# A change to a kernel

A Trainium2 kernel in Tile for eight cores. Each change is traced through the code before it is run; then its result is given, and at the end why.

## The inputs

From the reference program:

~~~python
kernel_name = 'mk_xattn_seq_d1_seqx_r2_51e4e8'
~~~

The reference program's inputs, by name, type and shape, before any split over the cores:

~~~text
x: bfloat16 [4, 2048, 640]
ctx_768: bfloat16 [4, 154, 384]
L0_xattn_Wq: bfloat16 [640, 640]
L0_xattn_Wk: bfloat16 [384, 640]
L0_xattn_Wv: bfloat16 [384, 640]
L0_xattn_Wq_ca: bfloat16 [4, 640]
L0_xattn_Wk_ca: bfloat16 [384, 640]
L0_xattn_Wv_ca: bfloat16 [384, 640]
L0_xattn_Wout: bfloat16 [640, 640]
L0_xattn_b_out: bfloat16 [640]
~~~

## The kernel

This version passes the check below.

~~~python
import ml_dtypes
import numpy as np
from concourse import mybir, bass
from concourse.libnrt import PhysicalAddress, get_dma_mask_from_physical, logical_to_physical_core_id
BATCH = ("core_a", "core_b")
F32 = mybir.dt.float32
BF = mybir.dt.bfloat16
ALU = mybir.AluOpType
AX = mybir.AxisListType
ACTF = mybir.ActivationFunctionType
H, NH, D, SK, CAD, S = 640, 8, 80, 150, 384, 2048
SC = float(1.0 / np.sqrt(80.0))
CQ = 193
PAIRS = [(j, h) for j in range(5) for h in range(NH) if max(128 * j, D * h) < min(128 * j + 128, D * h + D)]
JH = [[h for (jj, h) in PAIRS if jj == j] for j in range(5)]
JOFF = [PAIRS.index((j, JH[j][0])) for j in range(5)]
def input_shard_spec():
    return {"x": (BATCH, None, None), "ctx_768": (BATCH, None, None)}
def _consts():
    p = np.arange(128)
    m = np.zeros((128, 5, 8), np.float32)
    for j in range(5):
        for h in range(8):
            v = 128 * j + p - D * h
            m[:, j, h] = (v >= 0) & (v < D)
    mask2 = np.stack([((p // 4) % 8) == h for h in range(8)], 1).astype(np.float32)
    sel = np.zeros((128, 128), np.float32)
    for t in range(4):
        sel[t] = (p % 4) == t
    cb = np.concatenate([np.eye(128, dtype=np.float32), sel, m.reshape(128, 40), mask2], 1).astype(ml_dtypes.bfloat16)
    idx = np.linspace(0, CAD - 1, S).astype(np.int64)
    e = np.zeros((2, 98, 1024), np.float32)
    for half in range(2):
        for t in range(1024):
            w = t // 512
            c = idx[1024 * half + t] - 191 * half - 95 * w
            e[half, c, t] = 1.0
    return cb, e.astype(ml_dtypes.bfloat16)
def kernel(tc, ins, outs):
    nc = tc.nc
    out = outs[0]
    x, ctx = ins["x"], ins["ctx_768"]
    W = {k: ins["L0_xattn_" + k][:] if k == "b_out" else ins["L0_xattn_" + k][:, :] for k in ("Wq", "Wk", "Wv", "Wq_ca", "Wk_ca", "Wv_ca", "Wout", "b_out")}
    cb, e = _consts()
    grp = np.repeat(np.eye(32, dtype=np.float32), 4, axis=0)
    id_d = nc.inline_tensor(np.concatenate([np.eye(128, dtype=np.float32), grp], 1), name="const_i")
    cb_d = nc.inline_tensor(cb, name="const_b")
    e_d = nc.inline_tensor(e, name="const_e")
    pid = nc.sync.partition_id()
    half = nc.sync.snap(pid % 2)
    big = tc.sbuf_pool(name="big", bufs=1)
    work = tc.sbuf_pool(name="work", bufs=2)
    psA = tc.psum_pool(name="psA", bufs=2)
    psB = tc.psum_pool(name="psB", bufs=3)
    psU = tc.psum_pool(name="psU", bufs=1)
    with big as bp, work as wp, psA as pa, psB as pb, psU as pu:
        T = lambda shape, dt, name: bp.tile(shape, dt, name=name)
        NT = 8
        y = [T([128, H], BF, f"y{i}") for i in range(NT)]
        EN = mybir.EngineType
        early = tc.sbuf_pool(name="early", bufs=1)
        ep = early.__enter__()
        T2 = lambda shape, dt, name: ep.tile(shape, dt, name=name)
        ctx1 = T2([128, CAD], BF, "ctx1")
        ctx2 = T2([26, CAD], BF, "ctx2")
        can = T2([4, CAD], BF, "can")
        wqca = T2([4, H], BF, "wqca")
        cbt = T([128, cb.shape[1]], BF, "cbt")
        et = T([98, 1024], BF, "et")
        xT = T2([128, 5, 1024], BF, "xT")
        wq = T2([128, 5, H], BF, "wq")
        wqT = T2([128, 5, H], BF, "wqT")
        wk = T2([128, 3, 320], BF, "wk")
        wv = T2([128, 3, 320], BF, "wv")
        wkca = T2([128, 3, H], BF, "wkca")
        wvca = T2([128, 3, 320], BF, "wvca")
        wo = T([128, 5, H], BF, "wo")
        xb = T([128, NT, H], BF, "xb")
        bb = T([128, H], BF, "bb")
        wz = T2([128, 512], BF, "wz")
        mine, far = half * 320, 320 - half * 320
        def wload(t, w):
            nc.sync.dma_start(out=t[:], in_=w.rearrange("(k p) f -> p k f", p=128))
        def wcols(t, w, c0, n0=0):
            nc.sync.dma_start(out=t[:, :, n0:n0 + 320], in_=w[:, bass.ds(c0, 320)].rearrange("(k p) f -> p k f", p=128))
        tok0 = [half * 1024, half * 1024 + 512]
        def xtload(g):
            nc.sync.dma_start_transpose(out=xT[:, :, 512 * g:512 * g + 512], in_=x[0, bass.ds(tok0[g], 512), :])
        manual = tc.manual_schedule(engines={EN.PE, EN.Activation, EN.DVE, EN.Pool, EN.SP})
        manual.__enter__()
        idf_t = T([128, 160], F32, "idf")
        idf = idf_t[:, 0:128]
        nc.scalar.dma_start(out=cbt[:], in_=cb_d[:, :])
        nc.scalar.dma_start(out=wqca[:], in_=W["Wq_ca"])
        nc.scalar.dma_start(out=can[:], in_=ctx[0, 150:154, :])
        xtload(0)
        nc.scalar.dma_start(out=ctx1[:], in_=ctx[0, 0:128, :])
        nc.scalar.dma_start(out=ctx2[:], in_=ctx[0, 128:154, :])
        wcols(wq, W["Wq"], mine)
        wcols(wq, W["Wq"], far, 320)
        halfv = nc.vector.snap(nc.vector.partition_id() % 2)
        xtload(1)
        nc.sync.dma_start_transpose(out=wqT[:], in_=W["Wq"])
        wload(wkca, W["Wk_ca"])
        wcols(wk, W["Wk"], mine)
        wcols(wvca, W["Wv_ca"], mine)
        wcols(wv, W["Wv"], mine)
        nc.sync.dma_start(out=et[:], in_=e_d[bass.ds(half, 1), :, :].squeeze(0))
        nc.sync.dma_start(out=idf_t[:], in_=id_d[:, :])
        mask1 = cbt[:, 256:296].rearrange("p (j h) -> p j h", h=8)
        mask2 = cbt[:, 296:304]
        idb = cbt[:, 0:128]
        sel = cbt[0:4, 128:256]
        bank = lambda dt=F32, nm="pb": pb.tile([128, 512 if dt == F32 else 1024], dt, name="pb")
        nc.vector.memset(wz[:], 0.0)
        dummy = wp.tile([128, 1], F32, name="dummy")
        nc.scalar.activation(dummy[:], wz[:, 0:1], ACTF.Exp)
        encT = T2([128, 3, 288], BF, "encT")
        caT = T2([128, 3, 160], BF, "caT")
        xbt = T2([128, 16, 8, 32], BF, "xbt")
        vz = T([128, 10, 160], BF, "vz")
        pp = [T([128, 8, 160], BF, f"pp{i}") for i in range(2)]
        nc.gpsimd.memset(encT[:, :, 144:160], 0.0)
        nc.gpsimd.memset(caT[:], 0.0)
        nc.gpsimd.memset(xbt[:, 0:8], 0.0)
        nc.gpsimd.memset(xbt[:, 0:8, :, 24:25], 1.0)
        nc.gpsimd.memset(vz[:, 0:5], 0.0)
        for t in pp:
            nc.gpsimd.memset(t[:, :, 150:160], 0.0)
        ps = bank()
        for i in range(5):
            nc.tensor.matmul(ps[:], wz[:, 0:128], wz[:], start=True, stop=True)
        ps = bank(BF)
        for j in range(5):
            nc.tensor.transpose(ps[:, 4 * j:4 * j + 4], wqca[:, 128 * j:128 * j + 128], idb[0:4, 0:4])
        wbd = T2([128, 5, 8, 4], BF, "wbd")
        nc.vector.tensor_tensor(
            wbd[:], ps[:, 0:20].rearrange("p (j t) -> p j t", t=4).unsqueeze(2).to_broadcast([128, 5, 8, 4]),
            mask1.unsqueeze(3).to_broadcast([128, 5, 8, 4]), ALU.mult)
        ps = bank()
        nc.tensor.matmul(ps[:, 0:CAD], sel, can[:], start=True, stop=True)
        psca = ps
        cabd = T2([128, 8, CQ], BF, "cabd")
        def cabuild(h0, h1):
            nc.vector.tensor_tensor(
                cabd[:, h0:h1], psca[:, bass.ds(halfv * 191, CQ)].unsqueeze(1).to_broadcast([128, h1 - h0, CQ]),
                mask2[:, h0:h1].unsqueeze(2).to_broadcast([128, h1 - h0, CQ]), ALU.mult)
        cabd2 = cabd[:].rearrange("p h c -> p (h c)")
        mu = T([128, 1], F32, "mu")
        fence = T([128, 2], BF, "fence")
        kp = T([128, 4, 128], BF, "kp")
        kraw = T2([128, 2, 128], F32, "kraw")
        kfar = T2([128, 2, 128], F32, "kfar")
        qT = T([128, 5, 1024], BF, "qT")
        pca = {}
        def enctr():
            ps = bank(BF)
            ps3 = ps[:, 0:480].rearrange("p (k c) -> p k c", c=160)
            for k in range(3):
                nc.tensor.transpose(ps3[:, k, 0:128], ctx1[:, 128 * k:128 * k + 128], idb)
                nc.tensor.transpose(ps3[:, k, 128:154], ctx2[:, 128 * k:128 * k + 128], idb[0:26, 0:26])
            nc.vector.tensor_copy(encT[:, :, 0:150], ps3[:, :, 0:150])
            nc.vector.tensor_copy(caT[:, :, 150:154], ps3[:, :, 150:154])
            nc.vector.tensor_copy(encT[:, :, 160:288], encT[:, :, 0:128])
        def kprime(g):
            ps = bank()
            for k in range(5):
                for q in range(4):
                    nc.tensor.matmul(ps[32 * q:32 * q + 32, 0:128], wbd[:, k].rearrange("p h t -> p (h t)"),
                                     xT[:, k, 512 * g + 128 * q:512 * g + 128 * q + 128],
                                     start=(k == 0), stop=(k == 4), skip_group_check=True)
            if g == 0:
                for k in range(5):
                    for q in range(4):
                        nc.tensor.matmul(ps[32 * q:32 * q + 32, 128:129], wbd[:, k].rearrange("p h t -> p (h t)"),
                                         xT[:, k, 0:1], start=False, stop=(k == 4), skip_group_check=True)
                nc.vector.tensor_scalar(kp[:, g, :], ps[:, 0:128], ps[:, 128:129], SC, op0=ALU.subtract, op1=ALU.mult)
                nc.vector.tensor_copy(mu[:], ps[:, 128:129])
            else:
                nc.vector.tensor_scalar(kp[:, g, :], ps[:, 0:128], mu[:], SC, op0=ALU.subtract, op1=ALU.mult)
            nc.vector.tensor_copy(kraw[:, g, :], ps[:, 0:128])
        def kprime_far():
            nc.vector.tensor_scalar(kp[:, 2:4, :], kfar[:], mu[:], SC, op0=ALU.subtract, op1=ALU.mult)
        def quad(g, hp):
            if hp == 0:
                pca[g] = ep.tile([128, 4, 8 * CQ], BF, name="pca", bufs=3)
            t = pca[g]
            ss = [pa.tile([128, 2, 512], F32, name="s") for _ in range(2)]
            for q in range(4):
                nc.tensor.matmul(ss[q // 2][:, q % 2, 0:2 * CQ], kp[32 * q:32 * q + 32, g, :],
                                 cabd2[32 * q:32 * q + 32, 2 * CQ * hp:2 * CQ * hp + 2 * CQ], start=True, stop=True)
            for a in range(2):
                nc.scalar.activation(t[:, 2 * a:2 * a + 2, 2 * CQ * hp:2 * CQ * hp + 2 * CQ], ss[a][:, :, 0:2 * CQ], ACTF.Exp)
        held = {}
        def qproj(g, m, eng=None, k0=0, k1=5):
            if k0 == 0:
                held[g, m] = bank()
            ps = held[g, m]
            for k in range(k0, k1):
                nc.tensor.matmul(ps[:], wq[:, k, 128 * m:128 * m + 128], xT[:, k, 512 * g:512 * g + 512],
                                 start=(k == 0), stop=(k == 4))
            if k1 < 5:
                return
            if eng is None:
                nc.vector.tensor_copy(qT[:, m, 512 * g:512 * g + 512], ps[:])
            else:
                nc.scalar.copy(qT[:, m, 512 * g:512 * g + 512], ps[:])
        u = pu.tile([128, 512], F32, name="u")
        def xbproj(g):
            for a in range(2):
                ps = bank()
                p4 = ps[:].rearrange("p (t h x) -> p t h x", t=2, h=8)
                for t in range(2):
                    kt = 4 * g + 2 * a + t
                    for j in range(5):
                        n = len(JH[j])
                        nc.tensor.matmul(p4[:, t, JH[j][0]:JH[j][0] + n, 0:24], xT[:, j, 128 * kt:128 * kt + 128],
                                         bbk[:, JOFF[j]:JOFF[j] + n, :],
                                         start=(t == 0 and j == 0), stop=(j == 4), skip_group_check=True)
                nc.vector.tensor_copy(xbt[:, 4 * g + 2 * a:4 * g + 2 * a + 2, :, 0:24], p4[:, :, :, 0:24])
        def capv(g):
            for q in range(4):
                kt = 4 * g + q
                for h in range(8):
                    r = 32 * (h % 4)
                    nc.tensor.matmul(u[r:r + 32, CQ * (h // 4):CQ * (h // 4) + CQ], xbt[:, kt, h, :],
                                     pca[g][:, q, CQ * h:CQ * h + CQ],
                                     start=(kt == 0 and h < 4), stop=(kt == 15), skip_group_check=True)
        qd = tc.dram_tile([H, 512], BF, name="qd")
        qh = T([80, 8, 1024], BF, "qh")
        kh = T([80, 8, SK], BF, "kh")
        kT = T2([128, 3, SK], BF, "kT")
        def qmap():
            nc.sync.dma_start(out=qd[:, :].rearrange("(j p) t -> p j t", p=128), in_=qT[:, :, 0:512])
            nc.sync.dma_start(out=qh[:, :, 0:512], in_=qd[:, :].rearrange("(h d) t -> d h t", d=80))
        def remap(dst, src, j, heads):
            for h in heads:
                lo, hi = max(128 * j, D * h), min(128 * j + 128, D * h + D)
                nc.sync.dma_start(out=dst(h)[lo - D * h:hi - D * h], in_=src(j)[lo - 128 * j:hi - 128 * j])
        def qmap1(j):
            remap(lambda h: qh[:, h, 512:1024], lambda j: qT[:, j, 512:1024], j, JH[j])
        def kproj():
            ps = bank()
            for j in range(3):
                m = 128 if j < 2 else 64
                for k in range(3):
                    nc.tensor.matmul(ps[0:m, SK * j:SK * j + SK], wk[:, k, 128 * j:128 * j + m], encT[:, k, 0:SK],
                                     start=(j == 0 and k == 0), stop=(k == 2), skip_group_check=True)
            nc.vector.tensor_scalar_mul(kT[:, 0:2, :].rearrange("p j c -> p (j c)"), ps[:, 0:2 * SK], SC)
            nc.vector.tensor_scalar_mul(kT[0:64, 2, :], ps[0:64, 2 * SK:3 * SK], SC)
            for j in range(3):
                remap(lambda h: kh[:, h, :], lambda j: kT[:, j, :], j, [h for h in JH[j] if h < 4])
        k2 = T([128, 5, 4], F32, "k2")
        k2d = T([128, 5, 3], F32, "k2d")
        k2b = T([128, 5, 8, 3], BF, "k2b")
        bbk = T([128, 12, 24], BF, "bbk")
        def k2proj():
            ps = bank()
            pk = ps[:, 0:20].rearrange("p (j t) -> p j t", t=4)
            for j in range(5):
                for k in range(3):
                    nc.tensor.matmul(pk[:, j, :], wkca[:, k, 128 * j:128 * j + 128], caT[:, k, 150:154],
                                     start=(j == 0 and k == 0), stop=(k == 2), skip_group_check=True)
            nc.vector.tensor_scalar_mul(k2[:], pk, SC)
            nc.vector.tensor_tensor(k2d[:], k2[:, :, 0:3], k2[:, :, 3:4].to_broadcast([128, 5, 3]), ALU.subtract)
            nc.vector.tensor_tensor(k2b[:], k2d[:].unsqueeze(2).to_broadcast([128, 5, 8, 3]),
                                    mask1.unsqueeze(3).to_broadcast([128, 5, 8, 3]), ALU.mult)
        def bproj():
            ps = bank()
            pbm = ps[:, 0:120].rearrange("p (j x) -> p j x", x=24)
            for jo in range(5):
                for j in range(5):
                    nc.tensor.matmul(pbm[:, jo, :], wqT[:, j, 128 * jo:128 * jo + 128], k2b[:, j].rearrange("p h t -> p (h t)"),
                                     start=(jo == 0 and j == 0), stop=(j == 4), skip_group_check=True)
            for j in range(5):
                n = len(JH[j])
                nc.vector.tensor_tensor(
                    bbk[:, JOFF[j]:JOFF[j] + n, :], pbm[:, j, :].unsqueeze(1).to_broadcast([128, n, 24]),
                    mask1[:, j, JH[j][0]:JH[j][0] + n].unsqueeze(2).to_broadcast([128, n, 24]), ALU.mult)
        VC = [sorted({(128 * c) // 160, (128 * c + 127) // 160}) for c in range(10)]
        def vproj(cs, eng):
            ps = bank()
            off, cps = 0, []
            for c in cs:
                n = 80 * len(VC[c])
                st = (128 * c) % 160
                h0 = VC[c][0]
                for k in range(3):
                    nc.tensor.matmul(ps[:, off:off + n], encT[:, k, st:st + 128], wv[:, k, 80 * h0:80 * h0 + n],
                                     start=(c == cs[0] and k == 0), stop=(k == 2), skip_group_check=True)
                split = 160 - st if st else 128
                for i, h in enumerate(VC[c]):
                    lo, hi = (0, min(split, 128)) if i == 0 else (split, 128)
                    r = lo
                    while r < hi:
                        step = min(hi - r, {0: 128, 32: 32, 64: 64, 96: 32}[r])
                        cps.append((r, step, c, 80 * i, off + 80 * i))
                        r += step
                off += n
            for r, step, c, o, po in cps:
                if eng == "act":
                    nc.scalar.copy(vz[r:r + step, c, o:o + 80], ps[r:r + step, po:po + 80])
                else:
                    nc.vector.tensor_copy(vz[r:r + step, c, o:o + 80], ps[r:r + step, po:po + 80])
        v2 = T([128, 4, 80], BF, "v2")
        def v2proj():
            ps = bank()
            for k in range(3):
                nc.tensor.matmul(ps[:, 0:320], caT[:, k, 26:154], wvca[:, k, :], start=(k == 0), stop=(k == 2))
            nc.vector.tensor_copy(v2[96:128].rearrange("p h d -> p (h d)"), ps[96:128, 0:320])
        def v2place():
            for h in range(4):
                c, r = divmod(160 * h + 150, 128)
                nc.sync.dma_start(out=vz[r:r + 4, c, 0:80], in_=v2[124:128, h, :])
        def warm(n):
            ps = bank()
            for i in range(n):
                nc.tensor.matmul(ps[:], wz[:, 0:128], wz[:], start=True, stop=True)
        p2e = T([128, NT, 8, 4], F32, "p2e")
        s4 = T([98, 2, 8, 4], F32, "s4")
        nc.vector.memset(s4[:], 0.0)
        def expand(w):
            ps = bank()
            for i in range(4):
                nc.tensor.matmul(ps[:, 32 * i:32 * i + 32], et[:, 512 * w + 128 * i:512 * w + 128 * i + 128], p2[:, w, :],
                                 start=(i == 0), stop=True, skip_group_check=True)
            p3 = ps[:, 0:128].rearrange("p (i x) -> p i x", x=32)
            for a in range(2):
                o = halfv * 16 if a == 0 else 16 - halfv * 16
                nc.vector.tensor_copy(p2e[:, 4 * w:4 * w + 4, 4 * a:4 * a + 4, :].rearrange("p i h t -> p i (h t)"), p3[:, :, bass.ds(o, 16)])
        st = {}
        def score(i, a, now=True):
            tk = slice(128 * i, 128 * i + 128)
            if a == 0:
                st[i] = dict(nm=wp.tile([128, 8], F32, name="nm"), l=wp.tile([128, 8], F32, name="l"), rl=wp.tile([128, 8], F32, name="rl"),
                             PT=wp.tile([128, 10, 128], BF, name="PT"), O=wp.tile([128, 8, 80], BF, name="O"), OT=wp.tile([128, 5, 128], BF, name="OT"))
            nm, l = st[i]["nm"], st[i]["l"]
            s = pa.tile([128, 2, 512], F32, name="s")
            for k in range(4):
                nc.tensor.matmul(s[:, k // 2, SK * (k % 2):SK * (k % 2) + SK], qh[:, 4 * a + k, tk], kh[:, 4 * a + k, :],
                                 start=(k % 2 == 0), stop=(k % 2 == 1), skip_group_check=True)
            st[i][a] = s
            if now:
                rowmax(i, a)
        def rowmax(i, a):
            nc.vector.tensor_reduce(st[i]["nm"][:, 4 * a:4 * a + 4], st[i][a][:, :, 0:300].rearrange("p b (h k) -> p b h k", k=SK),
                                    AX.X, ALU.max, negate=True)
        def expo(i, a):
            P, nm, l, s = pp[i % 2], st[i]["nm"], st[i]["l"], st[i][a]
            for k in range(4):
                h = 4 * a + k
                nc.scalar.activation(P[:, h, 0:SK], s[:, k // 2, SK * (k % 2):SK * (k % 2) + SK], ACTF.Exp,
                                     bias=nm[:, h:h + 1], accum_out=l[:, h:h + 1])
        def pca_(i, a):
            P, l = pp[i % 2], st[i]["l"]
            hs = slice(4 * a, 4 * a + 4)
            nc.gpsimd.tensor_tensor(P[:, hs, 150:154], p2e[:, i, hs, :], l[:, hs].unsqueeze(2).to_broadcast([128, 4, 4]), ALU.mult)
        def xbadd(i):
            nc.gpsimd.tensor_tensor(xb[:, i, :], xb[:, i, :], bb[:], ALU.add)
        def ptr(i, a):
            PT = st[i]["PT"]
            Pf = pp[i % 2][:].rearrange("p h k -> p (h k)")
            ps = bank(BF)
            for c in range(5):
                cc_ = 5 * a + c
                nc.tensor.transpose(ps[:, 128 * c:128 * c + 128], Pf[:, 128 * cc_:128 * cc_ + 128], idb)
            if a:
                nc.vector.reciprocal(st[i]["rl"][:], st[i]["l"][:])
                nc.vector.tensor_copy(PT[:, 5:10, :].rearrange("p c t -> p (c t)"), ps[:, 0:640])
            else:
                nc.scalar.copy(PT[:, 0:5, :].rearrange("p c t -> p (c t)"), ps[:, 0:640])
        def pv(i, a):
            PT, O, rl, l = st[i]["PT"], st[i]["O"], st[i]["rl"], st[i]["l"]
            ps = bank()
            for c in range(5 * a, 5 * a + 5):
                n = 80 * len(VC[c])
                o = 80 * (VC[c][0] - 4 * a)
                nc.tensor.matmul(ps[:, o:o + n], PT[:, c, :], vz[:, c, 0:n], start=(c == 5 * a), stop=(c == 5 * a + 4), skip_group_check=True)
            nc.vector.tensor_tensor(O[:, 4 * a:4 * a + 4, :], ps[:, 0:320].rearrange("p (h d) -> p h d", d=80),
                                    rl[:, 4 * a:4 * a + 4].unsqueeze(2).to_broadcast([128, 4, 80]), ALU.mult)
        def otr(i):
            O, OT = st[i]["O"], st[i]["OT"]
            Of = O[:].rearrange("p h d -> p (h d)")
            ps, p2_ = bank(BF), pu.tile([128, 1024], BF, name="u")
            for j in range(5):
                o = p2_[:, 128 * (j - 3):128 * (j - 3) + 128] if j >= 3 else ps[:, 128 * j:128 * j + 128]
                nc.tensor.transpose(o, Of[:, 128 * j:128 * j + 128], idb)
            nc.vector.tensor_copy(OT[:, 0:3, :].rearrange("p c t -> p (c t)"), ps[:, 0:384])
            nc.scalar.copy(OT[:, 3:5, :].rearrange("p c t -> p (c t)"), p2_[:, 0:256])
        def wout(i, a):
            OT = st[i]["OT"]
            ps = pu.tile([128, 512], F32, name="u") if a else bank()
            for j in range(5):
                nc.tensor.matmul(ps[:, 0:320], OT[:, j, :], wo[:, j, 320 * a:320 * a + 320], start=(j == 0), stop=(j == 4))
            nc.vector.tensor_tensor(y[i][:, 320 * a:320 * a + 320], ps[:, 0:320], xb[:, i, 320 * a:320 * a + 320], ALU.add)
        LIMIT = 60.0
        camax = T2([128, 1], F32, "camax")
        kmax = T2([128, 1], F32, "kmax")
        okf = T2([1, 2], F32, "okf")
        oki = T2([1, 1], mybir.dt.int32, "oki")
        def guard():
            nc.vector.tensor_reduce(kmax[:], kp[:].rearrange("p g k -> p (g k)"), AX.X, ALU.max, apply_absolute_value=True)
            nc.vector.tensor_tensor(kmax[:], kmax[:], camax[:], ALU.mult)
        def guard2():
            ps = bank()
            nc.tensor.matmul(ps[0:1, 0:32], kmax[:], idf_t[:, 128:160], start=True, stop=True)
            nc.vector.tensor_reduce(okf[:, 0:1], ps[0:1, 0:32], AX.X, ALU.max)
            nc.vector.tensor_scalar(oki[:], okf[:, 0:1], LIMIT, None, op0=ALU.is_le)
        mx4 = T2([98, 4], F32, "mx4")
        mx1 = T2([98, 1], F32, "mx1")
        nmB = T2([98, 2, 128], BF, "nmB")
        pex = T2([128, CQ], BF, "pex")
        cah = T2([128, CQ], BF, "cah")
        kpg = T2([128, 128], BF, "kpg")
        xbh = T2([128, 4, 32], BF, "xbh")
        def exact(tp):
            tph = tp[0:98, :].rearrange("p (w h x) -> p w h x", w=2, h=8)
            with tc.For_i(0, 8) as h:
                nc.vector.tensor_copy(cah[:], cabd[:, bass.ds(h, 1), :].squeeze(1))
                for w in range(2):
                    for q in range(4):
                        ps = bank()
                        nc.tensor.matmul(ps[0:98, :], cah[32 * q:32 * q + 32, 95 * w:95 * w + 98],
                                         kp[32 * q:32 * q + 32].rearrange("p g k -> p (g k)"), start=True, stop=True)
                        nc.vector.tensor_reduce(mx4[:, q:q + 1], ps[0:98, :], AX.X, ALU.max)
                    nc.vector.tensor_reduce(mx1[:], mx4[:], AX.X, ALU.max, negate=True)
                    nc.vector.tensor_copy(nmB[:, w, :], mx1[:].to_broadcast([98, 128]))
                acc = bank()
                nc.tensor.matmul(acc[0:98, 0:64], wz[:, 0:98], wz[:, 0:64], start=True, stop=False, skip_group_check=True)
                with tc.For_i(0, 4) as g:
                    nc.vector.tensor_copy(kpg[:], kp[:, bass.ds(g, 1), :].squeeze(1))
                    nc.vector.tensor_copy(xbh[:], xbt[:, bass.ds(g * 4, 4), bass.ds(h, 1), :].squeeze(2))
                    for q in range(4):
                        ps = bank()
                        nc.tensor.matmul(ps[:, 0:CQ], kpg[32 * q:32 * q + 32, :], cah[32 * q:32 * q + 32, :],
                                         start=True, stop=False, skip_group_check=True)
                        nc.tensor.matmul(ps[:, 0:98], nmB[:, 0, :], idb[0:98, 0:98], start=False, stop=False, skip_group_check=True)
                        nc.tensor.matmul(ps[:, 98:CQ], nmB[:, 1, :], idb[0:98, 3:98], start=False, stop=True, skip_group_check=True)
                        nc.scalar.activation(pex[:], ps[:, 0:CQ], ACTF.Exp)
                        for w in range(2):
                            nc.tensor.matmul(acc[0:98, 32 * w:32 * w + 32], pex[:, 95 * w:95 * w + 98], xbh[:, q, :],
                                             start=False, stop=False, skip_group_check=True)
                nc.vector.tensor_copy(tph[:, :, bass.ds(h, 1), :].squeeze(2), acc[0:98, 0:64].rearrange("p (w x) -> p w x", w=2))
        cabuild(0, 2)
        warm(2)
        kprime(0)
        warm(1)
        quad(0, 0)
        cabuild(2, 4)
        cabuild(4, 6)
        cabuild(6, 8)
        nc.vector.tensor_reduce(camax[:], psca[:, 0:CAD], AX.X, ALU.max, apply_absolute_value=True)
        enctr()
        qproj(0, 0, None, 0, 3)
        quad(0, 1)
        qproj(0, 0, None, 3, 5)
        qproj(0, 1, None, 0, 3)
        quad(0, 2)
        qproj(0, 1, None, 3, 5)
        qproj(0, 2, None, 0, 3)
        quad(0, 3)
        kprime(1)
        nc.gpsimd.tensor_copy(fence[:, 0:1], xT[:, 4, 1023:1024])
        nc.gpsimd.tensor_copy(fence[:, 1:2], wqT[:, 4, 639:640])
        with tc.collective(replica_groups=[list(range(8))], shared_outs=[kfar[:], xbt[:, 8:16], kh[:, 4:8, :], vz[:, 5:10, :]],
                           sems=4, stream="swap") as cx:
            def swap(dst, src, sem):
                for arm in tc.SwitchCoreId([EN.Pool], n=512):
                    rank = arm.logical % 8
                    tgt = logical_to_physical_core_id(arm.logical - rank + (rank ^ 1), arm.node_id_4, trn_type="TRN2")
                    pa_ = PhysicalAddress.from_phys(tgt)
                    cx.remote_dma(dst, src, remote_sem=sem, pid=pa_.pnc, routing_id=pa_.rid,
                                  dma_engine_mask=get_dma_mask_from_physical(arm.pa.phys, tgt))
            swap(kfar[:], kraw[:], cx.sems[0])
            cx.wait_inc(cx.sems[0], 16, acquire=[kfar[:]])
            qproj(0, 2, None, 3, 5)
            quad(1, 0)
            qproj(0, 3)
            quad(1, 1)
            qproj(0, 4)
            qmap()
            quad(1, 2)
            k2proj()
            kproj()
            quad(1, 3)
            kprime_far()
            bproj()
            vproj((3, 4), "dve")
            quad(2, 0)
            xbproj(0)
            v2proj()
            quad(2, 1)
            xbproj(1)
            swap(kh[:, 4:8, :], kh[:, 0:4, :], cx.sems[2])
            swap(xbt[:, 8:16], xbt[:, 0:8], cx.sems[1])
            vproj((0, 1, 2), "dve")
            v2place()
            quad(2, 2)
            guard()
            capv(0)
            quad(2, 3)
            swap(vz[:, 5:10, :], vz[:, 0:5, :], cx.sems[3])
            cx.wait_inc(cx.sems[1], 16, acquire=[xbt[:, 8:16]])
            cx.wait_inc(cx.sems[2], 16, acquire=[kh[:, 4:8, :]])
            cx.wait_inc(cx.sems[3], 16, acquire=[vz[:, 5:10, :]])
            qproj(1, 0)
            qmap1(0)
            nc.sync.dma_start(out=xb[:], in_=x[0, bass.ds(half * 1024, 1024), :].rearrange("(t p) f -> p t f", p=128))
            nc.sync.dma_start(out=bb[:], in_=W["b_out"].partition_broadcast(128))
            nc.sync.dma_start(out=wo[:, 0:2, :], in_=W["Wout"][bass.ds(mine, 256), :].rearrange("(k p) f -> p k f", p=128))
            nc.sync.dma_start(out=wo[0:64, 2, :], in_=W["Wout"][bass.ds(mine + 256, 64), :])
            nc.sync.dma_start(out=wo[64:128, 2, :], in_=W["Wout"][bass.ds(far, 64), :])
            nc.sync.dma_start(out=wo[:, 3:5, :], in_=W["Wout"][bass.ds(far + 64, 256), :].rearrange("(k p) f -> p k f", p=128))
            quad(3, 0)
            guard2()
            capv(1)
            quad(3, 1)
            qproj(1, 1)
            qmap1(1)
            ok = nc.values_load(oki[:], engines=[EN.PE, EN.Activation, EN.DVE, EN.Pool, EN.SP], skip_runtime_bounds_check_because="0/1 flag, only compared")
            quad(3, 2)
            qproj(1, 2)
            qmap1(2)
            xbadd(0)
            xbadd(1)
            quad(3, 3)
            capv(2)
        score(0, 0)
        capv(3)
        us = T2([128, 2, 2, 98], F32, "us")
        rl2 = T([98, 2, 8], F32, "rl2")
        prod = T2([98, 2, 8, 24], F32, "prod")
        m2 = T([98, 2, 8], F32, "m2")
        e4 = T([98, 2, 8, 4], F32, "e4")
        l2 = T([98, 2, 8], F32, "l2")
        p2 = T([98, 2, 32], BF, "p2")
        tp = pu.tile([128, 512], F32, name="u")
        tv = tp[0:98, :].rearrange("p (w h x) -> p w h x", w=2, h=8)
        def soft1(w):
            nc.vector.reciprocal(rl2[:, w], tv[:, w, :, 24])
            nc.vector.tensor_tensor(prod[:, w], tv[:, w, :, 0:24], rl2[:, w].unsqueeze(2).to_broadcast([98, 8, 24]), ALU.mult)
            nc.vector.tensor_reduce(s4[:, w, :, 0:3], prod[:, w].rearrange("p h (y t) -> p y t h", t=3), AX.X, ALU.add)
            nc.vector.tensor_reduce(m2[:, w], s4[:, w], AX.X, ALU.max)
            nc.vector.tensor_tensor(e4[:, w], s4[:, w], m2[:, w].unsqueeze(2).to_broadcast([98, 8, 4]), ALU.subtract)
        def soft2(w):
            nc.scalar.activation(e4[:, w], e4[:, w], ACTF.Exp)
        def soft3(w):
            nc.vector.tensor_reduce(l2[:, w], e4[:, w], AX.X, ALU.add)
            nc.vector.reciprocal(l2[:, w], l2[:, w])
            nc.vector.tensor_tensor(p2[:, w].rearrange("p (h t) -> p h t", t=4), e4[:, w], l2[:, w].unsqueeze(2).to_broadcast([98, 8, 4]), ALU.mult)
        uw = u[:, 0:2 * CQ].rearrange("p (a c) -> p a c", a=2)
        for w in range(2):
            nc.scalar.copy(us[:, w], uw[:, :, 95 * w:95 * w + 98])
        expo(0, 0)
        score(0, 1)
        for w in range(2):
            for a in range(2):
                nc.tensor.transpose(tp[0:98, 256 * w + 128 * a:256 * w + 128 * a + 128], us[:, w, a, :], idf)
        with tc.If(ok >= 1, preferred_fallthrough_block=False) as safe:
            pass
        with safe.Else():
            exact(tp)
        soft1(0)
        qproj(1, 3, "act")
        qmap1(3)
        soft2(0)
        expo(0, 1)
        soft3(0)
        score(1, 0, False)
        qproj(1, 4, None, 0, 3)
        expand(0)
        qproj(1, 4, None, 3, 5)
        qmap1(4)
        pca_(0, 0)
        pca_(0, 1)
        rowmax(1, 0)
        ptr(0, 0)
        ptr(0, 1)
        expo(1, 0)
        pca_(1, 0)
        score(1, 1)
        soft1(1)
        soft2(1)
        expo(1, 1)
        pca_(1, 1)
        pv(0, 0)
        pv(0, 1)
        soft3(1)
        expand(1)
        early.__exit__(None, None, None)
        late = tc.sbuf_pool(name="late", bufs=1)
        lp = late.__enter__()
        evA = [lp.tile([128, 3, H], BF, name=f"evA{i}") for i in range(NT)]
        evB = [lp.tile([128, 4, H], BF, name=f"evB{i}") for i in range(NT)]
        ov = out.rearrange("b (h t p) f -> p t (b h) f", h=2, p=128)
        with tc.collective(replica_groups=[list(range(8))], shared_outs=[t[:] for t in evA + evB], sems=2 * NT) as cc:
            def send(i, c0, c1, sA, sB):
                for arm in tc.SwitchCoreId([EN.Pool], n=512):
                    rank = arm.logical % 8
                    tgt = logical_to_physical_core_id(arm.logical - rank, arm.node_id_4, trn_type="TRN2")
                    pa_ = PhysicalAddress.from_phys(tgt)
                    if rank == 0:
                        if i == 0:
                            cc.wait_entry_barrier(synchronizes=[t[:] for t in evA + evB])
                        cc.wait_inc(sA, 3 * 16, acquire=[evA[i][:, :, c0:c1]])
                        cc.wait_inc(sB, 4 * 8, acquire=[evB[i][:, :, c0:c1]])
                    else:
                        dst = evA[i][:, rank - 1, c0:c1] if rank < 4 else evB[i][:, rank - 4, c0:c1]
                        cc.remote_dma(dst, y[i][:, c0:c1], remote_sem=sA if rank < 4 else sB, pid=pa_.pnc, routing_id=pa_.rid,
                                      dma_engine_mask=get_dma_mask_from_physical(arm.pa.phys, tgt))
                nc.sync.dma_start(out=ov[:, i, 0, c0:c1], in_=y[i][:, c0:c1], cond=(pid == 0))
                nc.sync.dma_start(out=ov[:, i, 1:4, c0:c1], in_=evA[i][:, :, c0:c1], cond=(pid == 0))
                nc.sync.dma_start(out=ov[:, i, 4:8, c0:c1], in_=evB[i][:, :, c0:c1], cond=(pid == 0))
            for i in range(1, NT + 1):
                n = i + 1 < NT
                if n:
                    score(i + 1, 0)
                if i < NT:
                    ptr(i, 0)
                otr(i - 1)
                if i < NT:
                    ptr(i, 1)
                if n:
                    expo(i + 1, 0)
                    pca_(i + 1, 0)
                    score(i + 1, 1)
                    expo(i + 1, 1)
                    pca_(i + 1, 1)
                    xbadd(i + 1)
                if i < NT:
                    pv(i, 0)
                wout(i - 1, 0)
                if i < NT:
                    pv(i, 1)
                wout(i - 1, 1)
                send(i - 1, 0, 640, cc.sems[2 * i - 2], cc.sems[2 * i - 1])
        manual.__exit__(None, None, None)
        late.__exit__(None, None, None)
~~~

## The check

Each version is built for the chip and then run in the instruction-level simulator with its race detector on. The run must end, and the outputs must be finite and agree with the reference within bounds. A version can fail by a data race, a semaphore race, a deadlock, NaN or inf, wrong values, a read of memory that it has not written, or a refusal by the build. The simulator fills memory that was never written with NaN and refuses most reads of bytes that still belong to an earlier tile. Tile gives a tile its slot at its first write; tiles of one tag take their slots in the order in which the code first writes them, while other ready work may be reordered; a deadlock over slots is found when the kernel is built.

## Change 1, to the kernel above

~~~diff
--- before.py
+++ after.py
@@ -199,8 +199,10 @@
             for k in range(k0, k1):
                 nc.tensor.matmul(ps[:], wq[:, k, 128 * m:128 * m + 128], xT[:, k, 512 * g:512 * g + 512],
                                  start=(k == 0), stop=(k == 4))
-            if k1 < 5:
-                return
+            if k1 == 5 and eng != "later":
+                qevac(g, m, eng)
+        def qevac(g, m, eng=None):
+            ps = held[g, m]
             if eng is None:
                 nc.vector.tensor_copy(qT[:, m, 512 * g:512 * g + 512], ps[:])
             else:
@@ -345,9 +347,9 @@
         def rowmax(i, a):
             nc.vector.tensor_reduce(st[i]["nm"][:, 4 * a:4 * a + 4], st[i][a][:, :, 0:300].rearrange("p b (h k) -> p b h k", k=SK),
                                     AX.X, ALU.max, negate=True)
-        def expo(i, a):
+        def expo(i, a, k0=0, k1=4):
             P, nm, l, s = pp[i % 2], st[i]["nm"], st[i]["l"], st[i][a]
-            for k in range(4):
+            for k in range(k0, k1):
                 h = 4 * a + k
                 nc.scalar.activation(P[:, h, 0:SK], s[:, k // 2, SK * (k % 2):SK * (k % 2) + SK], ACTF.Exp,
                                      bias=nm[:, h:h + 1], accum_out=l[:, h:h + 1])
@@ -536,23 +538,30 @@
         p2 = T([98, 2, 32], BF, "p2")
         tp = pu.tile([128, 512], F32, name="u")
         tv = tp[0:98, :].rearrange("p (w h x) -> p w h x", w=2, h=8)
-        def soft1(w):
+        def s_rl(w):
             nc.vector.reciprocal(rl2[:, w], tv[:, w, :, 24])
+        def s_prod(w):
             nc.vector.tensor_tensor(prod[:, w], tv[:, w, :, 0:24], rl2[:, w].unsqueeze(2).to_broadcast([98, 8, 24]), ALU.mult)
+        def s_sum(w):
             nc.vector.tensor_reduce(s4[:, w, :, 0:3], prod[:, w].rearrange("p h (y t) -> p y t h", t=3), AX.X, ALU.add)
+        def s_max(w):
             nc.vector.tensor_reduce(m2[:, w], s4[:, w], AX.X, ALU.max)
+        def s_sub(w):
             nc.vector.tensor_tensor(e4[:, w], s4[:, w], m2[:, w].unsqueeze(2).to_broadcast([98, 8, 4]), ALU.subtract)
-        def soft2(w):
+        def s_exp(w):
             nc.scalar.activation(e4[:, w], e4[:, w], ACTF.Exp)
-        def soft3(w):
+        def s_l(w):
             nc.vector.tensor_reduce(l2[:, w], e4[:, w], AX.X, ALU.add)
+        def s_rec(w):
             nc.vector.reciprocal(l2[:, w], l2[:, w])
+        def s_p2(w):
             nc.vector.tensor_tensor(p2[:, w].rearrange("p (h t) -> p h t", t=4), e4[:, w], l2[:, w].unsqueeze(2).to_broadcast([98, 8, 4]), ALU.mult)
         uw = u[:, 0:2 * CQ].rearrange("p (a c) -> p a c", a=2)
         for w in range(2):
             nc.scalar.copy(us[:, w], uw[:, :, 95 * w:95 * w + 98])
         expo(0, 0)
         score(0, 1)
+        qproj(1, 4, "later", 0, 2)
         for w in range(2):
             for a in range(2):
                 nc.tensor.transpose(tp[0:98, 256 * w + 128 * a:256 * w + 128 * a + 128], us[:, w, a, :], idf)
@@ -560,32 +569,47 @@
             pass
         with safe.Else():
             exact(tp)
-        soft1(0)
-        qproj(1, 3, "act")
+        s_rl(0)
+        s_rl(1)
+        s_prod(0)
+        s_prod(1)
+        s_sum(0)
+        s_max(0)
+        s_sub(0)
+        expo(0, 1, 0, 2)
+        s_exp(0)
+        s_sum(1)
+        expo(0, 1, 2, 4)
+        s_l(0)
+        s_max(1)
+        s_rec(0)
+        s_sub(1)
+        s_p2(0)
+        qproj(1, 3, "later")
+        qproj(1, 4, "later", 2, 5)
+        expand(0)
+        s_exp(1)
+        qevac(1, 3, "act")
         qmap1(3)
-        soft2(0)
-        expo(0, 1)
-        soft3(0)
         score(1, 0, False)
-        qproj(1, 4, None, 0, 3)
-        expand(0)
-        qproj(1, 4, None, 3, 5)
-        qmap1(4)
+        score(1, 1, False)
         pca_(0, 0)
         pca_(0, 1)
         rowmax(1, 0)
+        qevac(1, 4, "act")
+        qmap1(4)
         ptr(0, 0)
+        expo(1, 0)
         ptr(0, 1)
-        expo(1, 0)
+        s_l(1)
+        rowmax(1, 1)
+        s_rec(1)
+        s_p2(1)
         pca_(1, 0)
-        score(1, 1)
-        soft1(1)
-        soft2(1)
         expo(1, 1)
         pca_(1, 1)
         pv(0, 0)
         pv(0, 1)
-        soft3(1)
         expand(1)
         early.__exit__(None, None, None)
         late = tc.sbuf_pool(name="late", bufs=1)
~~~

### Trace

**Step 1. The diff.**
- `qproj`: the evacuation moves into a new `qevac(g, m, eng)`, called when `k1 == 5 and eng != "later"`. Touches the tag `pb` (3 slots of one bank) and `qT`.
- `expo` gains `k0, k1` (defaults 0, 4). Touches `pp`, `nm`, `l` and an `s` tile.
- `soft1/2/3` are split into nine `s_*` functions over `rl2, prod, s4, m2, e4, l2, p2`.
- `qproj(1, 4, "later", 0, 2)` is added before the transposes into `tp`, so its bank is held across the `If`.
- The tail is reordered: `s_*` for both windows, `expo(0, 1)` in two halves, `qproj(1, 3)`/`qproj(1, 4)` with delayed `qevac`, and `score(1, 1, False)` earlier with its own `rowmax(1, 1)`.

**Step 2. `qproj` for the old callers.**
`qproj(0, 0, None, 0, 3)` has `k1 = 3`, so there is no evacuation; `qproj(0, 0, None, 3, 5)` evacuates from `held[0, 0]`. `qproj(1, 0)` runs k=0..4 and evacuates on the vector engine. `qevac` is a closure defined before any call is made. For (1, 4), k=0,1 is issued with `start` at k=0, then k=2,3,4 with `stop` at 4: five contractions, each once. For (1, 3), all five run, with no evacuation until `qevac(1, 3, "act")`. Both chunks of `qT` get exactly one writer before `qmap1(3)` and `qmap1(4)`, each placed after its `qevac`.

**Step 3. Can an open accumulation group survive the `If`?**
The bank of `held[1, 4]` is left half summed while `exact(tp)` may run with `start=True` matmuls. The Trainium skill's PSUM page says that a starting matmul clears has_written only over its own 2 KiB bank and the quadrants written. `held[1, 4]` is still live, so its slot cannot be given to a `ps` or `acc` of `exact`; the transposes write the `u` bank. Nothing clears its bits, and k=2 adds to k=0,1.

**Step 4. Does `exact` still have enough `pb` slots?**
Three slots, one held, two left. Per h: eight `ps` tiles, each freed by its `tensor_reduce` into `mx4`; then `acc` takes one slot. In the inner loop each `ps` takes the last one: three matmuls, the activation into `pex` frees it, then two matmuls into `acc`. The next `ps` waits only for that activation, which waits only for earlier PE work. First, middle and last q look the same. `acc` is freed by the copy into `tph`. Maximum in use: held + `acc` + `ps` = 3. No cycle.

**Step 5. `pb` after the `If`.**
First writes in order: `held[1, 3]`, `expand(0)`, `ptr(0, 0)`, `ptr(0, 1)`, `pv(0, 0)`, `pv(0, 1)`, `expand(1)`. At `expand(0)` the slots are (1, 4), (1, 3) and expand: 3 of 3. `expand(0)` is freed by its vector copies into `p2e`, the two held tiles by ACT copies. None of these three releases waits for a later `pb` tile: `qevac(1, 3)` follows `s_exp(1)`, which needs `s_sub(1)`, issued on DVE before expand's copies. `ptr(0, 0)` therefore gets a slot.

**Step 6. The `s` tiles, two slots.**
s(0,0) and s(0,1) fill both. s(1,0) needs `expo(0, 0)` finished; s(1,1) needs all of `expo(0, 1)`. Both halves (k 0..1, then 2..3) precede it on ACT, and between them lies only `s_exp(0)`, which needs `s_sub(0)`, fed by `tp` through PE work already issued. `score(0, 1)` keeps its `rowmax`, so `nm[:, 4:8]` exists. For s(1,1), `now=False` omits the rowmax; is `nm` read unwritten? `rowmax(1, 1)` stands before `expo(1, 1)`, and `rowmax(1, 0)` before `expo(1, 0)`. Later, `score(2, 0)` needs `expo(1, 0)`, issued before the loop.

**Step 7. The softmax chain, per window.**
w=0: rl, prod, sum, max, sub, exp, l, rec, p2, then `expand(0)`. w=1: rl, prod, sum, max, sub, exp, l, rec, p2, then `expand(1)`. Every name in the old three functions appears once for each window. The vector-to-ACT crossing at `e4[:, w]` and back is a data dependency that gets a semaphore from the framework; so do the vector read-after-writes. Windows use disjoint slices. Column 3 of `s4` stays at the memset zero.

**Step 8. Consumers of `p2e` and `l`.**
`pca_(0, a)` and `pca_(1, a)` read `p2e` for i=0,1, in `expand(0)`'s range 0:4. `expand(1)` fills 4:8, needed first by `pca_(4, ...)` inside the loop. `pca_(0, 1)` comes after both expo halves, so `l[:, 4:8]` is written; `ptr(0, 1)` reads all eight columns of `l` afterwards.

**Step 9. Queue order across engines, sought as a cycle.**
PE: qproj(1,3), qproj(1,4) rest, expand(0), score(1,0), score(1,1), ptr, pv, expand(1).
ACT: expo/s_exp mix, s_exp(1), qevac 3, qevac 4, ptr(0,0) copy, expo(1,0), expo(1,1).
DVE: s_* to s_p2(0), expand copies, rowmax(1,0), ptr(0,1), s_l(1), rowmax(1,1), s_rec(1), s_p2(1), pv.
The ptr(0,0) copy on ACT waits for PE transposes, which wait for pool `pca_(0, ...)`, which waits for expand(0)'s copies: all earlier. `rowmax(1, 1)` waits for score(1,1), which waits for expo(0,1). The `ptr(0, 1)` copy on DVE waits for transposes that need no later DVE work. Every edge points back in text.

**Step 10. Memory and lifetimes.**
`tp` is released after `s_prod(1)`; the next `u` tile is in `otr(0)`. `us`, `prod`, `xT`, `wq` have their last uses before `early.__exit__`. No tile is added. ACT reading an fp32 PSUM bank and writing bf16 SBUF in `qevac` is legal, as in the old `"act"` path. Is a PSUM bank shared by two engines at once? The PSUM skill page asks for guarding by bank × quadrant; each tile here owns whole banks, and reader and writer within a tile are linked by data (rowmax to expo through `nm`) or by bank tracking.

**Step 11. Weighing.**
No step left a fault. The riskiest new access is the half-summed `held[1, 4]` bank across the `If`; `held[g, m] = bank()` with its release only at `qevac(1, 4, "act")` keeps it apart, and `exact` fits in the other two slots. The forecast is that it passes.

Verdict before the run: it passes the check (chance of passing: 88 in 100).

### Result

The version deadlocked.

~~~text
concourse.bass_interp.DeadlockException: Deadlock detected!
Tile pb_2924 (needed by I-2910, BassTileConditionalBlock from kernel.py::568) is waiting for a slot of tag 'pb' (without tag= or offset=, a tile's tag is its name) of pool 'psB' (bufs=3); only 1 of that tag's slots is held (by pb_2903), but this control-flow block can't start until as many are free as its body uses.
If the tiles on a line above must be live at the same time, raise bufs= for their tag or give some of them another tag.
Core 0, ins I-2997, InstReciprocal from kernel.py::542 deadlocked waiting for instruction I-2996, InstTensorCopy from kernel.py::445 to complete in instruction I-2997
Core 0, ins I-2997, InstReciprocal from kernel.py::542 deadlocked waiting for instruction I-2910, BassTileConditionalBlock from kernel.py::568 to start in instruction I-2997
Core 0, ins I-2998, InstReciprocal from kernel.py::542 deadlocked waiting for instruction I-2996, InstTensorCopy from kernel.py::445 to complete in instruction I-2998
Core 0, ins I-2998, InstReciprocal from kernel.py::542 deadlocked waiting for instruction I-2997, InstReciprocal from kernel.py::542 to start in instruction I-2998
Core 0, ins I-2999, InstTensorTensor from kernel.py::544 deadlocked waiting for instruction I-2996, InstTensorCopy from kernel.py::445 to complete in instruction I-2999
Core 0, ins I-2999, InstTensorTensor from kernel.py::544 deadlocked waiting for instruction I-2997, InstReciprocal from kernel.py::542 to complete in instruction I-2999
Core 0, ins I-2999, InstTensorTensor from kernel.py::544 deadlocked waiting for instruction I-2998, InstReciprocal from kernel.py::542 to start in instruction I-2999
Core 0, ins I-3000, InstTensorTensor from kernel.py::544 deadlocked waiting for instruction I-2996, InstTensorCopy from kernel.py::445 to complete in instruction I-3000
Core 0, ins I-3000, InstTensorTensor from kernels/tile_own_
~~~

## Trying a fix

The message says that the conditional block at line 568, `with tc.If(...)`, waits for tag `pb` (bufs=3): one slot is held, by `pb_2903`, and the block cannot start until as many slots are free as its body uses. Counted back, `pb_2903` is likely `held[1, 4]`, opened by the added `qproj(1, 4, "later", 0, 2)` and released only by `qevac(1, 4, "act")` after the block. One held leaves two free, and the body must need three; step 4 took two as enough. Lines 542 and 544, `s_rl` and `s_prod`, wait behind the block, and line 445 is the copy into `tph` inside it; the last line is cut. All three slots must be free at the `If`. PSUM's eight banks are taken (4 `s`, 3 `pb`, 1 `u`), so the partial projection has to open after the block.

~~~diff
--- before.py
+++ after.py
@@ -562,5 +562,4 @@
         expo(0, 0)
         score(0, 1)
-        qproj(1, 4, "later", 0, 2)
         for w in range(2):
             for a in range(2):
@@ -570,4 +569,5 @@
         with safe.Else():
             exact(tp)
+        qproj(1, 4, "later", 0, 2)
         s_rl(0)
         s_rl(1)
~~~

No `pb` tile is then live across the block, as in the passing kernel. Afterwards (1, 4), (1, 3) and `expand(0)` take exactly three slots; the copies into `p2e` and the two ACT evacuations free them without needing a later `pb` tile. The contractions stay in order, k=0 to 4. The remaining risk is a second fault in the reordered tail that the build never reached; the queue orders show no cycle, so passing is likely. Chance of passing: 88 in 100.

The patched version passed the check.

The run confirms that the patched version passes, though it was not run on a chip. It cures the fault: no `pb` tile is held across the `If`. It gives up issuing two contractions of `qproj(1, 4)` before the block; the rest of the change stays. "has to open after the block" is too strong: `expo(0, 0)` frees one two-bank `s` slot before the block, and the body's `ps` and `acc` could use it.

## Why change 1 failed

Tile schedules an `If` with its body as one discrete unit, and the message gives the rule: the block "can't start until as many are free as its body uses". A tile held across it on the same tag must therefore fit beside the whole body's claim. Before the change, `qproj(1, 3, "act")` and `qproj(1, 4, None, 0, 3)` both stood after the block.

On a chip. The build stops while the instructions are being ordered, so no program exists and nothing reaches a chip.

The trace in hindsight. Step 4 went wrong. It asked the right question, "Does `exact` still have enough `pb` slots?", and answered "Maximum in use: held + `acc` + `ps` = 3. No cycle." That is the peak of live tiles if slots are handed out one by one inside the body. It assumed without checking that the block may start with two slots free and recycle them.

The printed code gives 8 `ps` tiles in the `w`, `q` loops, one `acc` and 4 `ps` tiles in the `g` body: 13 `bank()` calls for `bufs=3`. The calls share the tag's slots, so the body can claim three at most, and the passing kernel shows that three free are enough. Setting that against the two slots left by `held[1, 4]` would have raised the doubt.

Step 9 then declared "Every edge points back in text" without listing the block among its waiters. Step 11 repeats the false count when it says that "`exact` fits in the other two slots". Step 3 is right about the has_written bits, but keeping the bank live across the block is the very hold that stops it. The patched version opens that bank after the block, so the question no longer arises.

To carry over. When a change keeps a pool tile live across an `If` whose body draws on the same tag, count the slots that the whole body claims at its start, not the peak of its live tiles, and look for a release that stands after the block.
